# A change to a kernel

A Trainium2 kernel in Tile for eight cores. Each change is traced through the code before it is run; then its result is given, and at the end why.

## The inputs

From the reference program:

~~~python
kernel_name = 'mk_flamingo_gated_d1_seqx_r4_b375f2'
~~~

The reference program's inputs, by name, type and shape, before any split over the cores:

~~~text
x: bfloat16 [4, 512, 512]
ctx_1024: bfloat16 [4, 512, 256]
g_xattn: bfloat16 [1]
g_ffn: bfloat16 [1]
L0_xattn_in_proj_w: bfloat16 [512, 256]
L0_xattn_conv_w: bfloat16 [512, 4]
L0_xattn_conv_b: bfloat16 [512]
L0_xattn_x_proj_w: bfloat16 [48, 512]
L0_xattn_dt_proj_w: bfloat16 [512, 16]
L0_xattn_dt_proj_b: bfloat16 [512]
L0_xattn_A_log: bfloat16 [512, 16]
L0_xattn_D: bfloat16 [512]
L0_ffn_W1: bfloat16 [7, 512, 512]
L0_ffn_Wg: bfloat16 [7, 512, 512]
L0_ffn_W2: bfloat16 [7, 512, 512]
L0_ffn_Ws1: bfloat16 [512, 512]
L0_ffn_Wsg: bfloat16 [512, 512]
L0_ffn_Ws2: bfloat16 [512, 512]
L0_ffn_gate_w: bfloat16 [512, 7]
L0_ffn_gate_b: bfloat16 [7]
L0_ffn_biases: bfloat16 [7]
~~~

## The kernel

This version passes the check below. Parts that the changes do not touch are left out, as marked.

~~~python
import concourse.bass as bass
from concourse import mybir
from concourse.masks import make_identity
from concourse.kernels.custom_comms.mesh import tile_mesh_alltoall_device, tile_mesh_allgather_device
BF = mybir.dt.bfloat16
F32 = mybir.dt.float32
U32 = mybir.dt.uint32
I32 = mybir.dt.int32
ACT = mybir.ActivationFunctionType
ALU = mybir.AluOpType
AX = mybir.AxisListType
GROUPS = [list(range(8))]
B, L, DX, DM, NS, DR = 4, 512, 512, 256, 16, 16
NE = 7
CHUNKS = [(0, 256), (256, 256)]
# ... lines 16 to 18 left out
        "ctx_1024": (("core_b", "hbm"), None, None),
        "L0_xattn_dt_proj_w": ("core_a", None),
        "L0_xattn_dt_proj_b": ("core_a",),
        "L0_xattn_A_log": ("core_a", None),
        "L0_xattn_D": ("core_a",),
    }
def kernel(tc, ins, outs):
    nc = tc.nc
    out = outs[0]
    V, S, G, T = nc.vector, nc.scalar, nc.gpsimd, nc.tensor
    from contextlib import ExitStack
    with ExitStack() as es:
        const = es.enter_context(tc.sbuf_pool(name="const", bufs=1))
        work = es.enter_context(tc.sbuf_pool(name="work", bufs=2))
        dram = es.enter_context(tc.tile_pool(name="dram", bufs=1, space=bass.MemoryType.DRAM))
        psm = es.enter_context(tc.psum_pool(name="psm", bufs=1))
        ssm_sb = tc.sbuf_pool(name="ssm_sb", bufs=1)
        sp = ssm_sb.__enter__()
        S.preload_act_table_set("exp_and_others")
        order = tc.manual_schedule()
        order.__enter__()
        ctx_sb = sp.tile([128, 4, DM], BF, name="ctx_sb")
        w_sb = sp.tile([128, 2, 2, DM], BF, name="w_sb")
        nc.sync.dma_start(out=w_sb[:], in_=ins["L0_xattn_in_proj_w"][:, :].rearrange("(h p t) d -> p h t d", h=2, t=2))
        S.dma_start(out=ctx_sb[:], in_=ins["ctx_1024"][0].rearrange("(t p) d -> p t d", p=128))
        cw_bf = sp.tile([128, 2, 2, 4], BF, name="cw_bf")
        nc.sync.dma_start(out=cw_bf[:], in_=ins["L0_xattn_conv_w"][:, :].rearrange("(h p t) k -> p h t k", h=2, t=2))
        xp_sb = sp.tile([48, 512], BF, name="xp_sb")
        S.dma_start(out=xp_sb[:], in_=ins["L0_xattn_x_proj_w"][:, :])
        cb_row = sp.tile([128, 512], BF, name="cb_row")
        G.memset(cb_row[:], 0.0)
        nc.sync.dma_start(out=cb_row[0:1, :], in_=ins["L0_xattn_conv_b"][:].unsqueeze(0))
        dtw_sb = sp.tile([128, 2, DR], BF, name="dtw_sb")
        S.dma_start(out=dtw_sb[:], in_=ins["L0_xattn_dt_proj_w"][:, :].rearrange("(p t) r -> p t r", t=2))
        dtwT = sp.tile([DR + 1, 128, 2], BF, name="dtwT")
        nc.sync.dma_start(out=dtwT[DR:DR + 1, :, :].rearrange("o p t -> o (p t)"), in_=ins["L0_xattn_dt_proj_b"][:].unsqueeze(0))
        alog = sp.tile([128, 2, NS], BF, name="alog")
        S.dma_start(out=alog[:], in_=ins["L0_xattn_A_log"][:, :].rearrange("(p t) r -> p t r", t=2))
        bias_bc = const.tile([128, 8], BF, name="bias_bc")
        V.memset(bias_bc[:], -1e30)
        ident = const.tile([128, 128], BF, name="ident")
        make_identity(nc, ident[:])
        pidx_i = const.tile([128, 1], I32, name="pidx_i")
        G.iota(pidx_i[:], pattern=[[0, 1]], base=0, channel_multiplier=1)
        pid = nc.sync.partition_id()
        half_v = nc.vector.partition_id() // 4
        G.dma_start(out=bias_bc[:, 0:NE], in_=ins["L0_ffn_biases"][:].unsqueeze(0).broadcast_to([128, NE]))
        g_bf = const.tile([128, 2], BF, name="g_bf")
        G.dma_start(out=g_bf[:, 0:1], in_=ins["g_xattn"][:].unsqueeze(0).broadcast_to([128, 1]))
        G.dma_start(out=g_bf[:, 1:2], in_=ins["g_ffn"][:].unsqueeze(0).broadcast_to([128, 1]))
        D_bf = sp.tile([128, 2], BF, name="D_bf")
        G.dma_start(out=D_bf[:], in_=ins["L0_xattn_D"][:].rearrange("(p t) -> p t", t=2))
        gb_col = const.tile([NE, 1], BF, name="gb_col")
        G.dma_start(out=gb_col[:], in_=ins["L0_ffn_gate_b"][:].unsqueeze(1))
        gw_sb = sp.tile([128, 4, NE], BF, name="gw_sb")
        G.dma_start(out=gw_sb[:], in_=ins["L0_ffn_gate_w"][:, :].rearrange("(k p) e -> p k e", p=128))
        xflat = ins["x"][:, :, :].rearrange("b l d -> (b l) d")
        z_sb = sp.tile([128, 2, 512], BF, name="z_sb")
        nc.sync.dma_start(out=z_sb[:], in_=xflat[bass.ds((pid % 4) * 512 + (pid // 4) * 256, 256), :].rearrange("(p t) d -> p t d", t=2))
        xt_sb = []
        for c, (l0, Lc) in enumerate(CHUNKS):
# ... lines 80 to 84 left out
        w1s, wgs, w2s = [None] * 8, [None] * 8, [None] * 8
# ... lines 86 to 93 left out
        def load_all_weights():
# ... lines 95 to 97 left out
        ssm_ps = tc.psum_pool(name="ssm_ps", bufs=1)
        sps = ssm_ps.__enter__()
        def misc(shape, name, dt=F32, bufs=2):
            return psm.tile(shape, dt, name=name, tag="misc", bufs=bufs)
        mhalf = const.tile([128, 1], F32, name="mhalf")
        V.memset(mhalf[:], -0.5)
        halves = sp.tile([128, 256], BF, name="halves")
        G.memset(halves[:], 0.5)
        xpad = sp.tile([128, 4, 3 + 512], BF, name="xpad")
        V.memset(xpad[:, :, 0:3], 0.0)
        pidx = const.tile([128, 1], F32, name="pidx")
        V.tensor_copy(pidx[:], pidx_i[:])
        I4 = sp.tile([128, 128, 4], BF, name="I4")
        V.tensor_copy(I4[:], ident[:].unsqueeze(2).broadcast_to([128, 128, 4]))
        I16 = sp.tile([128, 128, NS], BF, name="I16")
        G.tensor_copy(I16[:], ident[:].unsqueeze(2).broadcast_to([128, 128, NS]))
        dtlo = []
        for c, (l0, Lc) in enumerate(CHUNKS):
# ... lines 116 to 121 stand in the diff
        for i in range(20):
            T.matmul(wps[:], warm[:], warm[:], start=True, stop=True)
        V.tensor_scalar(cw_bf[:], cw_bf[:], 0.5, None, op0=ALU.mult)
        diagcw = sp.tile([128, 4, 128, 4], BF, name="diagcw", tag="diag", bufs=1)
        def mk_diag(e):
            V.tensor_tensor(diagcw[:, e], I4[:], cw_bf[:, e // 2, e % 2, :].unsqueeze(1).broadcast_to([128, 128, 4]), op=ALU.mult)
        mk_diag(0)
        WT = sp.tile([128, 2, 4, 128], BF, name="WT")
        ctxT = sp.tile([128, 2, 512], BF, name="ctxT")
        for dk in range(2):
            pt = sps.tile([128, 4, 128], BF, name="ptw", tag="dbu", bufs=2)
            for e in range(4):
                T.transpose(pt[:, e, :], w_sb[:, e // 2, e % 2, dk * 128:(dk + 1) * 128], ident[:])
            (S.copy if dk else V.tensor_copy)(WT[:, dk], pt[:])
        for hl_ in range(2):
            pt = misc([128, 2, 2, 128], "pt", BF)
            for q in range(2):
                lt = hl_ * 2 + q
                for dk in range(2):
                    T.transpose(pt[:, dk, q, :], ctx_sb[:, lt, dk * 128:(dk + 1) * 128], ident[:])
# ... lines 142 to 150 stand in the diff
            xips[c, ep] = xp2
        def in_proj_ev(c, ep, cp):
            l0, Lc = CHUNKS[c]
            cp(xpad[:, ep * 2:ep * 2 + 2, 3 + l0:3 + l0 + Lc], xips[c, ep][:])
        zst, zrs = [], []
        def z_stats(t):
            st = work.tile([128, 6], F32, name="st")
# ... lines 158 to 171 stand in the diff
            xc = misc([128, 2, Lc], "xc")
            for q in range(2):
                e = ep * 2 + q
                for k in range(4):
                    T.matmul(xc[:, q, :], diagcw[:, e, :, k], xpad[:, e, l0 + k:l0 + k + Lc], start=(k == 0), stop=False)
                T.matmul(xc[:, q, :], cb_row[:, bass.ds((e // 2) * 256 + e % 2, 128, step=2)], halves[:, 0:Lc], start=False, stop=True)
            xcs[c, ep] = xc
        def conv_th(c, ep):
            xc = xcs[c, ep]
            th = work.tile([128, 2, CHUNKS[c][1]], BF, name="th")
            S.activation(th[:], xc[:], ACT.Tanh)
            xcs[c, ep] = xc, th
        def conv_u(c, ep):
            xc, th = xcs[c, ep]
            V.scalar_tensor_tensor(u[c][:, ep * 2:ep * 2 + 2, :], th[:], 1.0, xc[:], op0=ALU.add, op1=ALU.mult)
        for ep in range(2):
            in_proj_mm(0, ep)
            in_proj_ev(0, ep, S.copy if ep else V.tensor_copy)
        xpT = sp.tile([128, 4, 48], BF, name="xpT")
        xq = sps.tile([128, 4, 48], BF, name="xq", tag="y", bufs=1)
        for e in range(4):
            T.transpose(xq[:, e, :], xp_sb[:, bass.ds((e // 2) * 256 + e % 2, 128, step=2)], ident[0:48, 0:48])
        mk_diag(1)
        conv_mm(0, 0)
        An = sp.tile([128, 2, NS], F32, name="An")
        S.activation(An[:], alog[:], ACT.Exp)
        tg = const.tile([128, 2], F32, name="tg")
        S.activation(tg[:], g_bf[:], ACT.Tanh)
        conv_th(0, 0)
        mk_diag(2)
        mk_diag(3)
        conv_mm(0, 1)
        conv_th(0, 1)
        S.preload_act_table_set("natural_log_exp_and_others")
        V.tensor_copy(xpT[:], xq[:])
# ... lines 207 to 222 stand in the diff
        def xproj_mm(c):
            l0, Lc = CHUNKS[c]
            xd = misc([48, Lc], "xd")
            for e in range(4):
                T.matmul(xd[:], xpT[:, e, :], u[c][:, e, :], start=(e == 0), stop=(e == 3))
            nq = Lc // 128
            bt = misc([128, nq, NS], "bt")
            for q in range(nq):
                for e in range(4):
# ... lines 232 to 238 stand in the diff
            cb_t = sp.tile([128, NS // 2, Lc], BF, name=f"cbc{c}_{i}", tag=f"cbc{(2 * c + i) % 3}", bufs=1)
            nc.sync.dma_start(out=cb_t[:], in_=crows[c][i * 8:(i + 1) * 8, :].unsqueeze(0).broadcast_to([128, NS // 2, Lc]))
            cbc[c].append(cb_t)
        def xproj_bc(c):
            l0, Lc = CHUNKS[c]
            nq = Lc // 128
            bt_sb = sp.tile([128, nq, NS], BF, name=f"BT{c}")
            S.copy(bt_sb[:], bts[c][:])
            BT.append(bt_sb)
            crow = sp.tile([48, Lc], BF, name=f"crow{c}")
            S.copy(crow[32:48, :], xds[c][32:48, :])
            crow_d = dram.tile([NS, Lc], BF, name=f"crow_d{c}")
            nc.sync.dma_start(out=crow_d[:], in_=crow[32:48, :])
            crows.append(crow_d)
            cbc.append([])
            for i in range(2 if c == 0 else 1):
                load_c(c, i)
        def own_u(c):
            o = sp.tile([128, 2, CHUNKS[c][1]], BF, name=f"uo{c}")
            V.tensor_copy(o[:], u[c][:, bass.ds(half_v * 2, 2), :])
            uo.append(o)
        delta, du, duT, dps, xms = [], [], [], [], []
        def dt_mm(c):
            l0, Lc = CHUNKS[c]
            dp = misc([128, 2, Lc], "dp")
            dps.append(dp)
            for t in range(2):
                T.matmul(dp[:, t, :], dtwT[:, :, t], dtlo[c][:], start=True, stop=True)
        def dt_clamp(c):
            l0, Lc = CHUNKS[c]
# ... lines 269 to 285 stand in the diff
        def duT_mm(c, t):
            nq = CHUNKS[c][1] // 128
            tp = misc([128, nq, 128], "tp", BF)
            for q in range(nq):
                T.transpose(tp[:, q, :], du[c][:, t, q * 128:(q + 1) * 128], ident[:])
            tps_[c, t] = tp
        def duT_ev(c, t, cp):
            cp(duT[c][:, :, t, :], tps_[c, t][:])
        def mk_a0(c):
            for t in range(2):
                a = sp.tile([128, NS], BF, name=f"a0_{c}_{t}")
                S.activation(a[:], An[:, t, :], ACT.Exp, scale=delta[c][:, t, 0:1])
                a0[c, t] = a
        db = []
        def alloc_db(c):
            db.append([sp.tile([128, 128, NS], BF, name=f"db{c}_{q}", **(dict(tag="diag", bufs=1) if (c, q) == (1, 0) else {})) for q in range(CHUNKS[c][1] // 128)])
        alloc_db(0)
        def mk_db(c, q, n0, n1, eng):
            eng.tensor_tensor(db[c][q][:, :, n0:n1], I16[:, :, n0:n1], BT[c][:, q, n0:n1].unsqueeze(1).broadcast_to([128, 128, n1 - n0]), op=ALU.mult)
        xproj_mm(0)
        V.tensor_scalar(An[:], An[:], -1.0, None, op0=ALU.mult)
        tgh = const.tile([128, 2], F32, name="tgh")
        V.tensor_scalar(tgh[:], tg[:], 0.5, None, op0=ALU.mult)
        xproj_dtlo(0)
        dt_mm(0)
# ... lines 311 to 321 stand in the diff
        duT_mm(0, 0)
# ... lines 323 to 335 stand in the diff
            S.activation(zt[:], zns[t][:], ACT.Tanh, scale=0.5)
# ... lines 337 to 361 stand in the diff
            for kt in range(4):
                T.transpose(gq[:, kt, :], gw_sb[:, kt, :], ident[:])
            gT = sp.tile([NE, 4, 128], BF, name="gT")
            S.copy(gT[:], gq[:])
            gp = misc([128, 4, NE], "gp")
            for kt in range(4):
                T.matmul(gp[:, kt, :], gT[:, kt, :], sel8[0:NE, 0:NE], start=True, stop=True)
            S.copy(gwp[:], gp[:])
        a0h = {}
        GN = 4
        NG = NS // GN
        groups = [(c, t, g) for c in range(len(CHUNKS)) for t in range(2) for g in range(NG)]
        dAs, pbs, hs, hcs, ys, sends, recvs = {}, {}, {}, {}, {}, {}, {}
# ... lines 375 to 382 stand in the diff
        def mk_dBu(i):
            c, t, g = groups[i]
            Lc = CHUNKS[c][1]
            nq, per_bank = Lc // 128, 512 // Lc
            pb = sps.tile([128, GN, Lc], F32, name="pb", tag="dbu", bufs=2)
            for j in range(GN // per_bank):
                n0 = g * GN + j * per_bank
                js = slice(j * per_bank, (j + 1) * per_bank)
                for q in range(nq):
                    T.matmul(pb[:, js, q * 128:(q + 1) * 128], duT[c][:, q, t, :], db[c][q][:, :, n0:n0 + per_bank].rearrange("p l n -> p n l"),
                             start=(q == 0), stop=(q == nq - 1 and not c), skip_group_check=True)
                if c:
                    T.matmul(pb[:, js, 0:1], ident[:], a0h[c, t][:, n0:n0 + per_bank].unsqueeze(2), start=False, stop=True, skip_group_check=True)
            pbs[i] = pb
        def scan(i):
            c, t, g = groups[i]
            h = sp.tile([128, GN, CHUNKS[c][1]], BF, name="h", bufs=6)
            V.tensor_tensor_scan(h[:].rearrange("p a b -> p (a b)"), dAs[i][:].rearrange("p a b -> p (a b)"),
                                 pbs[i][:].rearrange("p a b -> p (a b)"), 0.0, op0=ALU.mult, op1=ALU.add)
            hs[i] = h
        def mk_hc(i):
# ... lines 404 to 410 stand in the diff
            gs = slice(g * GN, (g + 1) * GN)
            if (c + 1, t) not in a0h:
                a0h[c + 1, t] = const.tile([128, NS], BF, name=f"a0h{c}_{t}")
            G.tensor_tensor(a0h[c + 1, t][:, gs], a0[c + 1, t][:, gs], hs[i][:, :, CHUNKS[c][1] - 1], op=ALU.mult)
        def mk_y(i):
            c, t, g = groups[i]
            Lc = CHUNKS[c][1]
            if g == 0:
                ys[c, t] = sps.tile([128, Lc], F32, name="y", tag="y", bufs=1)
                T.matmul(ys[c, t][:], diagD[:, t, :], uo[c][:, t, :], start=True, stop=False)
            for j in range(GN):
                T.matmul(ys[c, t][:], ident[:], hcs[i][:, j, :], start=False, stop=(g == NG - 1 and j == GN - 1))
        def mk_send(c, t):
            l0, Lc = CHUNKS[c]
            if t == 0:
                sends[c] = const.tile([128, 8, 2, Lc // 8], BF, name=f"send{c}")
            V.scalar_tensor_tensor(sends[c][:, :, t, :], ys[c, t][:].rearrange("p (s l) -> p s l", s=8), tgh[:, 0:1],
                                   sz[:, t, l0:l0 + Lc].rearrange("p (s l) -> p s l", s=8), op0=ALU.mult, op1=ALU.mult)
# ... lines 429 to 432 left out
        x1s, xnT, wbc, outp = {}, {}, {}, {}
        def route_steps(c):
            l0, Lc = CHUNKS[c]
            n = Lc // 8
            tk = 4 * n
            st_ = {}
            def r0():
                recv = recvs[c]
                rv = work.tile([128, 2, 2, 4, n], BF, name="rv")
                for h in range(2):
                    V.tensor_copy(rv[:, h], recv[:, h * 4:(h + 1) * 4].rearrange("p b t l -> p t b l"))
                xp_ = misc([tk, 512], "x1p")
                T.matmul(xp_[:], ident[0:tk, 0:tk], xt_sb[c][:], start=True, stop=False, skip_group_check=True)
                for kt in range(4):
                    T.matmul(xp_[:, bass.ds((kt // 2) * 256 + kt % 2, 128, step=2)], rv[:, kt // 2, kt % 2].rearrange("p b l -> p (b l)"), ident[:], start=False, stop=(kt == 3), skip_group_check=True)
                st_["xp"] = xp_
            def r1():
                st = work.tile([tk, 6], F32, name="st2")
                V.bn_stats(st[:], st_["xp"][:])
                x1 = const.tile([tk, 512], F32, name=f"x1{c}")
                S.copy(x1[:], st_["xp"][:])
                x1s[c] = x1
                st_["st"] = st
            def r2():
                mv = work.tile([tk, 2], F32, name="mv2")
                V.bn_aggr(mv[:], st_["st"][:])
                ve = work.tile([tk, 1], F32, name="ve")
                V.tensor_scalar(ve[:], mv[:, 1:2], 1e-5, None, op0=ALU.add)
# ... lines 461 to 469 stand in the diff
                st_["xnp"] = xnp
# ... lines 471 to 476 stand in the diff
                T.matmul(lg[:], gb_col[:].broadcast_to([NE, tk]), sel8[0:NE, 0:NE], start=False, stop=True)
                xnT[c] = xn
                st_["lg"] = lg
            def r5():
                lg = st_["lg"]
                mx = work.tile([tk, 1], F32, name="mx")
                V.tensor_reduce(mx[:], lg[:], axis=AX.X, op=ALU.max, negate=True)
                pe = work.tile([tk, 8], F32, name="pe")
                G.memset(pe[:], 0.0)
                ps_ = work.tile([tk, 1], F32, name="psx")
                S.activation(pe[:, 0:NE], lg[:], ACT.Exp, bias=mx[:], accum_out=ps_[:])
                st_["pe"], st_["ps"] = pe, ps_
            def r6():
                pe = st_["pe"]
                rp = work.tile([tk, 1], F32, name="rp")
                V.reciprocal(rp[:], st_["ps"][:])
                bi = work.tile([tk, 8], F32, name="bi")
                V.scalar_tensor_tensor(bi[:], pe[:], rp[:], bsort[0:tk, :], op0=ALU.mult, op1=ALU.add)
                b8 = work.tile([tk, 8], F32, name="b8")
                V.max(b8[:], bi[:])
                wm = work.tile([tk, 8], F32, name="wm")
                ws = work.tile([tk, 1], F32, name="ws")
                V.scalar_tensor_tensor(wm[:], bi[:], b8[:, 2:3], pe[:], op0=ALU.is_ge, op1=ALU.mult, accum_out=ws[:])
# ... lines 500 to 513 stand in the diff
                else:
                    outp[c] = sps.tile([tk, 512], F32, name=f"outp{c}", tag="y", bufs=1)
            return [r0, r1, r2, r3, r4, r5, r6]
# ... lines 517 to 544 stand in the diff
                T.matmul(outp[c][:], hids[c, s][:, ht, :], w2s[s][:, ht, :], start=(first and ht == 0), stop=False, skip_group_check=True)
        def finish(c, tail):
# ... lines 547 to 589 stand in the diff
            if 0 <= i + LB < n_g and i + LB >= 0:
# ... lines 591 to 599 stand in the diff
                c, t, g = groups[k]
                if g == NG - 1:
# ... lines 602 to 623 stand in the diff
        def optional(c, s):
            if s >= NE:
                return
            with tc.If(nact > s):
                ex_xw(c, s, V)
                ex_mm(c, s)
                ex_act(c, s)
                ex_dve(c, s)
                ex_w2(c, s, False)
                optional(c, s + 1)
        with tc.sbuf_pool(name="tail_sb", bufs=1) as tail:
            nact_s = nc.sync.value_load(nact_i[0:1, 0:1], min_val=3, max_val=7)
            for s in range(NR, NE):
                load_routed(s, tail, cond=nact_s > s, bounds_check="skip_entire_dma")
# ... lines 638 to 653 stand in the diff
        ssm_ps.__exit__(None, None, None)
~~~

## The check

Each version is built for the chip and then run in the instruction-level simulator with its race detector on. The run must end, and the outputs must be finite and agree with the reference within bounds. A version can fail by a data race, a semaphore race, a deadlock, NaN or inf, wrong values, a read of memory that it has not written, or a refusal by the build. The simulator fills memory that was never written with NaN and refuses most reads of bytes that still belong to an earlier tile. Tile gives a tile its slot at its first write; tiles of one tag take their slots in the order in which the code first writes them, while other ready work may be reordered; a deadlock over slots is found when the kernel is built.

## Change 1, to the kernel above

~~~diff
--- before.py
+++ after.py
@@ -116,6 +116,16 @@
             dl = sp.tile([DR + 1, Lc], BF, name=f"dtlo{c}")
             G.memset(dl[:], 1.0)
             dtlo.append(dl)
+        dA_bufs = []
+        for i in range(5):
+            d = sp.tile([128, 4, 256], F32, name=f"dA{i}")
+            G.memset(d[:, :, 0:1], 0.0)
+            dA_bufs.append(d)
+        diagD = sp.tile([128, 2, 128], BF, name="diagD")
+        Dv = sp.tile([128, 2], F32, name="Dv")
+        G.tensor_copy(Dv[:], D_bf[:])
+        for t in range(2):
+            G.tensor_scalar(diagD[:, t, :], ident[:], Dv[:, t:t + 1], None, op0=ALU.mult)
         warm = sp.tile([128, 128], BF, name="warm")
         V.memset(warm[:], 0.0)
         wps = misc([128, 128], "wps")
@@ -142,9 +152,9 @@
             (S.copy if hl_ else V.tensor_copy)(ctxT[:, :, hl_ * 256:hl_ * 256 + 256], pt[:].rearrange("p a b c -> p a (b c)"))
         u = [sp.tile([128, 4, Lc], BF, name=f"u{c}") for c, (l0, Lc) in enumerate(CHUNKS)]
         xips = {}
-        def in_proj_mm(c, ep):
-            l0, Lc = CHUNKS[c]
-            xp2 = sps.tile([128, 2, Lc], F32, name="xip", tag="dbu", bufs=2)
+        def in_proj_mm(c, ep, **kw):
+            l0, Lc = CHUNKS[c]
+            xp2 = sps.tile([128, 2, Lc], F32, name="xip", **(kw or dict(tag="dbu", bufs=2)))
             for q in range(2):
                 for dk in range(2):
                     T.matmul(xp2[:, q, :], WT[:, dk, ep * 2 + q, :], ctxT[:, dk, l0:l0 + Lc], start=(dk == 0), stop=(dk == 1))
@@ -158,14 +168,25 @@
             V.bn_stats(st[:], z_sb[:, t, :])
             zst.append(st)
         def z_rstd():
+            mvs, ves = [], []
             for t in range(2):
-                mv = work.tile([128, 2], F32, name="mv")
-                V.bn_aggr(mv[:], zst[t][:])
-                ve = work.tile([128, 1], F32, name="zve")
-                V.tensor_scalar(ve[:], mv[:, 1:2], 1e-5, None, op0=ALU.add)
+                mvs.append(work.tile([128, 2], F32, name="mv"))
+                ves.append(work.tile([128, 1], F32, name="zve"))
+            for t in range(2):
+                V.bn_aggr(mvs[t][:], zst[t][:])
+            V.max(bsort[:], bias_bc[:])
+            for t in range(2):
+                V.tensor_scalar(ves[t][:], mvs[t][:, 1:2], 1e-5, None, op0=ALU.add)
+            for t in range(2):
                 rs = work.tile([128, 1], F32, name="rs")
-                G.tensor_tensor(rs[:], ve[:], mhalf[:], op=ALU.pow)
-                zrs.append((mv, rs))
+                G.tensor_tensor(rs[:], ves[t][:], mhalf[:], op=ALU.pow)
+                zrs.append((mvs[t], rs))
+            V.max_index(bidx[:], bsort[:], bias_bc[:])
+            V.tensor_scalar(thr[:], bsort[:, 2:3], -1.001, None, op0=ALU.add)
+            V.tensor_copy(bidx_f[:], bidx[:])
+            V.tensor_scalar(cand[:], bsort[:], thr[:], 0.0, op0=ALU.is_ge, op1=ALU.add, accum_out=nact_f[:])
+            V.tensor_scalar(sel8[:], bidx_f[0:8, :], pidx[0:8, :], None, op0=ALU.is_equal)
+            V.tensor_copy(nact_i[:], nact_f[:])
         xcs = {}
         def conv_mm(c, ep):
             l0, Lc = CHUNKS[c]
@@ -207,16 +228,22 @@
         dq = sps.tile([DR, 2, 128], BF, name="dq", tag="y", bufs=1)
         for t in range(2):
             T.transpose(dq[:, t, :], dtw_sb[:, t, :], ident[:])
-        for ep in range(2):
-            in_proj_mm(1, ep)
+        in_proj_mm(1, 0)
+        in_proj_ev(1, 0, S.copy)
         z_stats(0)
         conv_u(0, 0)
+        V.tensor_copy(dtwT[0:DR, :, :].rearrange("r p t -> r t p"), dq[:])
+        in_proj_mm(1, 1, tag="y", bufs=1)
         z_stats(1)
-        V.tensor_copy(dtwT[0:DR, :, :].rearrange("r p t -> r t p"), dq[:])
         conv_u(0, 1)
-        z_rstd()
         bsort = const.tile([128, 8], BF, name="bsort")
         bidx = const.tile([128, 8], U32, name="bidx")
+        thr = const.tile([128, 1], F32, name="thr")
+        cand = const.tile([128, 8], F32, name="cand")
+        nact_f = const.tile([128, 1], F32, name="nact_f")
+        nact_i = const.tile([128, 1], I32, name="nact_i")
+        bidx_f = const.tile([128, 8], F32, name="bidx_f")
+        sel8 = const.tile([8, 8], BF, name="sel8")
         uo, cbc, BT = [], [], []
         a0 = {}
         xds, bts = {}, {}
@@ -232,7 +259,7 @@
                     T.matmul(bt[:, q, :], u[c][:, e, q * 128:(q + 1) * 128], xpT[:, e, 16:32], start=(e == 0), stop=(e == 3))
             xds[c], bts[c] = xd, bt
         def xproj_dtlo(c):
-            V.tensor_copy(dtlo[c][0:DR, :], xds[c][0:DR, :])
+            (S.copy if c else V.tensor_copy)(dtlo[c][0:DR, :], xds[c][0:DR, :])
         crows = []
         def load_c(c, i):
             Lc = CHUNKS[c][1]
@@ -269,17 +296,15 @@
             xm = sp.tile([128, 2, Lc], F32, name=f"delta{c}")
             xms.append(xm)
             delta.append(xm)
-            for t in range(2):
-                V.tensor_scalar(xm[:, t, :], dps[c][:, t, :], 30.0, None, op0=ALU.min)
             du.append(sp.tile([128, 2, Lc], BF, name=f"du{c}"))
             duT.append(sp.tile([128, Lc // 128, 2, 128], BF, name=f"duT{c}"))
         def soft_act(c):
             for t in range(2):
-                S.activation(xms[c][:, t, :], xms[c][:, t, :], ACT.Exp)
-            for t in range(2):
+                S.activation(xms[c][:, t, :], dps[c][:, t, :], ACT.Abs)
+                S.activation(xms[c][:, t, :], xms[c][:, t, :], ACT.Exp, scale=-1.0)
                 S.activation(xms[c][:, t, :], xms[c][:, t, :], ACT.Ln, bias=1.0)
         def soft_max(c, t):
-            V.tensor_tensor(delta[c][:, t, :], dps[c][:, t, :], xms[c][:, t, :], op=ALU.max)
+            V.scalar_tensor_tensor(delta[c][:, t, :], dps[c][:, t, :], 0.0, xms[c][:, t, :], op0=ALU.max, op1=ALU.add)
         def mk_du(c, t, eng):
             eng.tensor_tensor(du[c][:, t, :], delta[c][:, t, :], uo[c][:, t, :], op=ALU.mult)
         tps_ = {}
@@ -311,11 +336,10 @@
         xproj_bc(0)
         own_u(0)
         dt_clamp(0)
-        in_proj_ev(1, 0, S.copy)
+        z_rstd()
         for g in range(4):
             mk_db(0, 1, 4 * g, 4 * g + 4, G)
         mk_db(0, 0, 0, 4, V)
-        in_proj_ev(1, 1, V.tensor_copy)
         soft_act(0)
         soft_max(0, 0)
         mk_du(0, 0, V)
@@ -323,13 +347,14 @@
         soft_max(0, 1)
         duT_ev(0, 0, V.tensor_copy)
         mk_du(0, 1, V)
-        duT_mm(0, 1)
         sz = sp.tile([128, 2, 512], BF, name="sz")
         zns, zts = [], []
         def sz_norm(t):
             mv, rs = zrs[t]
+            nb = work.tile([128, 1], F32, name="nb")
+            V.scalar_tensor_tensor(nb[:], mv[:, 0:1], -1.0, rs[:], op0=ALU.mult, op1=ALU.mult)
             zn = work.tile([128, 512], BF, name="zn")
-            V.tensor_scalar(zn[:], z_sb[:, t, :], mv[:, 0:1], rs[:], op0=ALU.subtract, op1=ALU.mult)
+            S.activation(zn[:], z_sb[:, t, :], ACT.Identity, scale=rs[:], bias=nb[:])
             zns.append(zn)
         def sz_th(t):
             zt = work.tile([128, 512], BF, name="zt")
@@ -337,25 +362,6 @@
             zts.append(zt)
         def sz_mul(t):
             V.scalar_tensor_tensor(sz[:, t, :], zts[t][:], 1.0, zns[t][:], op0=ALU.add, op1=ALU.mult)
-        diagD = sp.tile([128, 2, 128], BF, name="diagD")
-        def make_route_consts():
-            Dv = const.tile([128, 2], F32, name="Dv")
-            G.tensor_copy(Dv[:], D_bf[:])
-            for t in range(2):
-                G.tensor_scalar(diagD[:, t, :], ident[:], Dv[:, t:t + 1], None, op0=ALU.mult)
-        make_route_consts()
-        thr = const.tile([128, 1], F32, name="thr")
-        cand = const.tile([128, 8], F32, name="cand")
-        nact_f = const.tile([128, 1], F32, name="nact_f")
-        nact_i = const.tile([128, 1], I32, name="nact_i")
-        bidx_f = const.tile([128, 8], F32, name="bidx_f")
-        sel8 = const.tile([8, 8], BF, name="sel8")
-        def make_order():
-            V.tensor_scalar(thr[:], bsort[:, 2:3], -1.001, None, op0=ALU.add)
-            V.tensor_scalar(cand[:], bsort[:], thr[:], 0.0, op0=ALU.is_ge, op1=ALU.add, accum_out=nact_f[:])
-            V.tensor_copy(nact_i[:], nact_f[:])
-            V.tensor_copy(bidx_f[:], bidx[:])
-            V.tensor_scalar(sel8[:], bidx_f[0:8, :], pidx[0:8, :], None, op0=ALU.is_equal)
         gwp = const.tile([128, 4, NE], BF, name="gwp")
         def make_gate():
             gq = misc([NE, 4, 128], "gq", BF)
@@ -375,8 +381,7 @@
         def mk_dA(i):
             c, t, g = groups[i]
             Lc = CHUNKS[c][1]
-            dA = sp.tile([128, GN, Lc], F32, name="dA", bufs=5)
-            G.memset(dA[:, :, 0:1], 0.0)
+            dA = dA_bufs[i % 5]
             for j in range(GN):
                 S.activation(dA[:, j, 1:Lc], delta[c][:, t, 1:Lc], ACT.Exp, scale=An[:, t, g * GN + j:g * GN + j + 1])
             dAs[i] = dA
@@ -404,7 +409,7 @@
             c, t, g = groups[i]
             gs = slice(g * GN, (g + 1) * GN)
             hc = sp.tile([128, GN, CHUNKS[c][1]], BF, name="hc", bufs=3)
-            G.tensor_tensor(hc[:], hs[i][:], cbc[c][g * GN // 8][:, (g * GN) % 8:(g * GN) % 8 + GN, :], op=ALU.mult)
+            (V if i == len(groups) - 1 else G).tensor_tensor(hc[:], hs[i][:], cbc[c][g * GN // 8][:, (g * GN) % 8:(g * GN) % 8 + GN, :], op=ALU.mult)
             hcs[i] = hc
         def carry(i):
             c, t, g = groups[i]
@@ -461,9 +466,14 @@
                 r = work.tile([tk, 1], F32, name="r")
                 G.tensor_tensor(r[:], ve[:], mhalf[0:tk, 0:1], op=ALU.pow)
                 st_["mv"], st_["r"] = mv, r
-            def r3():
-                xr = work.tile([tk, 512], BF, name="xr")
-                V.tensor_scalar(xr[:], x1s[c][:], st_["mv"][:, 0:1], st_["r"][:], op0=ALU.subtract, op1=ALU.mult)
+            def r3(part=None):
+                if part is not True:
+                    xr = work.tile([tk, 512], BF, name="xr")
+                    V.tensor_scalar(xr[:], x1s[c][:], st_["mv"][:, 0:1], st_["r"][:], op0=ALU.subtract, op1=ALU.mult)
+                    st_["xr"] = xr
+                    if part is False:
+                        return
+                xr = st_["xr"]
                 xnp = misc([128, 4, tk], "xnp", BF)
                 for kt in range(4):
                     T.transpose(xnp[:, kt, :], xr[:, kt * 128:(kt + 1) * 128], ident[0:tk, 0:tk])
@@ -471,6 +481,9 @@
             def r4():
                 xn = const.tile([128, 4, tk], BF, name=f"xnT{c}")
                 S.copy(xn[:], st_["xnp"][:])
+                xw = const.tile([128, 4, tk], BF, name="xw", tag="xw", bufs=3)
+                S.activation(xw[:], st_["xnp"][:], ACT.Copy, scale=tgh[:, 1:2])
+                xws[c, 7] = xw
                 lg = misc([tk, NE], "lg")
                 for kt in range(4):
                     T.matmul(lg[:], xn[:, kt, :], gwp[:, kt, :], start=(kt == 0), stop=False)
@@ -500,14 +513,13 @@
                 V.reciprocal(ws[:], ws[:])
                 wf = work.tile([tk, 8], BF, name="wf")
                 V.tensor_scalar(wf[:], wm[:], ws[:], tgh[0:tk, 1:2], op0=ALU.mult, op1=ALU.mult)
-                V.tensor_copy(wf[:, 7:8], tgh[0:tk, 1:2])
                 wb = const.tile([128, 8, tk], BF, name=f"wbc{c}")
-                for q in (1, 0):
+                for q in (0, 1):
                     wbp = misc([128, 4, tk], "wbp")
-                    for j in range(4):
+                    for j in range(4 - q):
                         s = q * 4 + j
                         T.matmul(wbp[:, j, :], wf[:, s:s + 1].broadcast_to([tk, 128]), ident[0:tk, 0:tk], start=True, stop=True)
-                    S.copy(wb[:, q * 4:(q + 1) * 4, :], wbp[:])
+                    S.copy(wb[:, q * 4:q * 4 + 4 - q, :], wbp[:, 0:4 - q, :])
                 wbc[c] = wb
                 if c == 0:
                     outp[c] = psm.tile([tk, 512], F32, name=f"outp{c}", tag=f"outp{c}", bufs=1)
@@ -517,28 +529,34 @@
         xws, hpss, ths, hids = {}, {}, {}, {}
         def ex_xw(c, s, eng):
             tk = CHUNKS[c][1] // 2
-            xw = const.tile([128, 4, tk], BF, name="xw", tag="xw", bufs=2)
+            xw = const.tile([128, 4, tk], BF, name="xw", tag="xw", bufs=3)
             eng.tensor_tensor(xw[:], xnT[c][:], wbc[c][:, s, :].unsqueeze(1).broadcast_to([128, 4, tk]), op=ALU.mult)
             xws[c, s] = xw
-        def ex_mm(c, s):
+        def ex_mm(c, s, i=None):
             tk = CHUNKS[c][1] // 2
-            hps = sps.tile([128, 2, 4, tk], F32, name="hps", tag="dbu", bufs=2)
-            for i, (w, xx) in enumerate(((w1s, xnT[c]), (wgs, xws[c, s]))):
+            if not i:
+                if (c, s) == (1, 7):
+                    hpss[c, s] = [misc([128, 4, tk], f"hps_{q}")[:] for q in range(2)]
+                else:
+                    hp = sps.tile([128, 2, 4, tk], F32, name="hps", tag="dbu", bufs=2)
+                    hpss[c, s] = [hp[:, q] for q in range(2)]
+            hps = hpss[c, s]
+            for i_ in ((0, 1) if i is None else (i,)):
+                w, xx = ((w1s, xnT[c]), (wgs, xws.get((c, s))))[i_]
                 for ht in range(4):
                     for kt in range(4):
-                        T.matmul(hps[:, i, ht, :], w[s][:, kt, ht * 128:(ht + 1) * 128], xx[:, kt, :], start=(kt == 0), stop=(kt == 3))
-            hpss[c, s] = hps
+                        T.matmul(hps[i_][:, ht, :], w[s][:, kt, ht * 128:(ht + 1) * 128], xx[:, kt, :], start=(kt == 0), stop=(kt == 3))
         def ex_act(c, s):
             tk = CHUNKS[c][1] // 2
             th = const.tile([128, 4, tk], BF, name="eth", tag="eth", bufs=2)
-            S.activation(th[:], hpss[c, s][:, 0], ACT.Tanh, scale=0.5)
+            S.activation(th[:], hpss[c, s][0], ACT.Tanh, scale=0.5)
             ths[c, s] = th
         def ex_dve(c, s):
             tk = CHUNKS[c][1] // 2
             sl = const.tile([128, 4, tk], BF, name="esl", tag="esl", bufs=2)
-            V.scalar_tensor_tensor(sl[:], ths[c, s][:], 1.0, hpss[c, s][:, 0], op0=ALU.add, op1=ALU.mult)
+            V.scalar_tensor_tensor(sl[:], ths[c, s][:], 1.0, hpss[c, s][0], op0=ALU.add, op1=ALU.mult)
             hid = const.tile([128, 4, tk], BF, name="hid", tag="hid", bufs=2)
-            V.tensor_tensor(hid[:], sl[:], hpss[c, s][:, 1], op=ALU.mult)
+            V.tensor_tensor(hid[:], sl[:], hpss[c, s][1], op=ALU.mult)
             hids[c, s] = hid
         def ex_w2(c, s, first):
             for ht in range(4):
@@ -547,43 +565,44 @@
             l0, Lc = CHUNKS[c]
             n = Lc // 8
             tk = 4 * n
-            ob = tail.tile([tk, 512], BF, name=f"ob{c}")
-            V.tensor_tensor(ob[:], outp[c][:], x1s[c][:], op=ALU.add)
-            ev = tail.tile([tk, 8, 512], BF, name=f"every{c}")
-            tile_mesh_allgather_device(tc, ev[:], ob[:], "R p f -> S p R f", replica_groups=GROUPS)
-            for b in range(4):
-                eng = nc.sync if b % 2 else nc.scalar
-                eng.dma_start(out=out[b, l0:l0 + Lc, :].rearrange("(r j) d -> j r d", r=8), in_=ev[b * n:(b + 1) * n])
-        def sort_bias():
-            V.max_with_indices(bsort[:], bidx[:], bias_bc[:])
-            make_order()
+            for q in range(2):
+                qs = slice(q * 256, (q + 1) * 256)
+                ob = tail.tile([tk, 256], BF, name=f"ob{c}_{q}")
+                V.tensor_tensor(ob[:], outp[c][:, qs], x1s[c][:, qs], op=ALU.add)
+                ev = tail.tile([tk, 8, 256], BF, name=f"every{c}_{q}")
+                tile_mesh_allgather_device(tc, ev[:], ob[:], "R p f -> S p R f", replica_groups=GROUPS)
+                for b in range(4):
+                    eng = nc.sync if b % 2 else nc.scalar
+                    eng.dma_start(out=out[b, l0:l0 + Lc, qs].rearrange("(r j) d -> j r d", r=8), in_=ev[b * n:(b + 1) * n])
         R0, R1 = route_steps(0), route_steps(1)
         L0 = [7] + list(range(NR))
         extra = {
-            -1: [lambda: duT_ev(0, 1, S.copy), lambda: mk_db(0, 0, 4, 8, V)],
-            0: [lambda: mk_db(0, 0, 8, 16, V), lambda: conv_mm(1, 0), lambda: S.preload_act_table_set("exp_and_others"), lambda: conv_th(1, 0),
-                lambda: sz_norm(0), sort_bias, load_all_weights],
-            1: [lambda: conv_u(1, 0), lambda: sz_norm(1), lambda: conv_mm(1, 1), lambda: conv_th(1, 1), lambda: sz_th(0), lambda: sz_th(1),
+            -1: [lambda: duT_mm(0, 1), lambda: mk_db(0, 0, 4, 8, V), lambda: duT_ev(0, 1, S.copy)],
+            0: [lambda: mk_db(0, 0, 8, 16, V), lambda: in_proj_ev(1, 1, S.copy), lambda: conv_mm(1, 0), lambda: S.preload_act_table_set("exp_and_others"),
+                lambda: conv_th(1, 0), lambda: sz_norm(0), lambda: sz_norm(1), load_all_weights],
+            1: [lambda: conv_u(1, 0), lambda: conv_mm(1, 1), lambda: conv_th(1, 1), lambda: sz_th(0), lambda: sz_th(1),
                 lambda: S.preload_act_table_set("natural_log_exp_and_others")],
             2: [lambda: conv_u(1, 1), lambda: xproj_mm(1), lambda: sz_mul(0)],
-            3: [lambda: xproj_dtlo(1), lambda: dt_mm(1), lambda: xproj_bc(1), lambda: own_u(1), lambda: sz_mul(1)],
-            4: [lambda: dt_clamp(1), lambda: soft_act(1)],
-            5: [lambda: soft_max(1, 0), lambda: mk_du(1, 0, V), lambda: duT_mm(1, 0), lambda: soft_max(1, 1), lambda: mk_du(1, 1, V), lambda: duT_mm(1, 1),
-                lambda: duT_ev(1, 0, S.copy), lambda: duT_ev(1, 1, S.copy), lambda: mk_a0(1), lambda: S.preload_act_table_set("exp_and_others"),
-                lambda: [carry(j) for j in range(6)]],
-            6: [lambda: load_c(1, 1), lambda: alloc_db(1), lambda: mk_db(1, 0, 0, 8, V), lambda: mk_db(1, 1, 0, 8, V)],
+            3: [lambda: xproj_dtlo(1), lambda: xproj_bc(1), lambda: dt_mm(1), lambda: own_u(1), lambda: sz_mul(1)],
+            4: [lambda: dt_clamp(1), lambda: soft_act(1), lambda: alloc_db(1), lambda: mk_db(1, 1, 0, 8, V)],
+            5: [lambda: soft_max(1, 0), lambda: mk_du(1, 0, G), lambda: soft_max(1, 1), lambda: mk_du(1, 1, G), lambda: mk_a0(1),
+                lambda: S.preload_act_table_set("exp_and_others"), lambda: [carry(j) for j in range(6)]],
+            6: [lambda: duT_mm(1, 0), lambda: duT_mm(1, 1), lambda: duT_ev(1, 0, S.copy), lambda: duT_ev(1, 1, S.copy), lambda: load_c(1, 1),
+                lambda: mk_db(1, 0, 0, 8, V)],
             7: [lambda: mk_db(1, 0, 8, 16, V), lambda: mk_db(1, 1, 8, 16, V)],
             8: [make_gate],
-            11: [R0[0]],
-            12: [R0[1], R0[2]],
-            13: [R0[3], R0[4]],
-            14: [R0[5]],
-            15: [R0[6], lambda: ex_xw(0, 7, V), lambda: ex_mm(0, 7)],
+            10: [R0[0]],
+            11: [R0[1], R0[2]],
+            12: [R0[3], R0[4]],
+            13: [R0[5]],
+            14: [R0[6]],
+            15: [lambda: ex_xw(0, 0, V), lambda: ex_mm(0, 7, 0)],
+            16: [lambda: ex_act(0, 7)],
         }
         LA, LB, LY = 3, 1, 2
         n_g = len(groups)
         nA = 0
-        for i in range(-LA, n_g + LY + 1):
+        for i in range(-LA, n_g + LY):
             while nA < n_g and nA <= i + LA and groups[nA][0] < len(delta) and (groups[nA][0] == 0 or i >= 6):
                 mk_dA(nA)
                 nA += 1
@@ -591,9 +610,6 @@
                 mk_dBu(i + LB)
             if 0 <= i < n_g:
                 scan(i)
-                mk_hc(i)
-                if groups[i][0] + 1 < len(CHUNKS) and (groups[i][0] + 1, groups[i][1]) in a0:
-                    carry(i)
             k = i - LY
             if 0 <= k < n_g:
                 mk_y(k)
@@ -602,22 +618,49 @@
                     mk_send(c, t)
                     if t == 1:
                         a2a(c)
+            if 0 <= i < n_g:
+                mk_hc(i)
+                if groups[i][0] + 1 < len(CHUNKS) and (groups[i][0] + 1, groups[i][1]) in a0:
+                    carry(i)
             for f in extra.get(i, ()):
                 f()
-        moe = [(0, s) for s in L0]
-        ins_ = {1: [R1[0]], 2: [R1[1], R1[2]], 3: [R1[3], R1[4]], 4: [R1[5], R1[6]]}
-        for j, (c, s) in enumerate(moe):
-            if j:
-                ex_mm(c, s)
-            if j + 1 < len(moe):
-                ex_xw(c, moe[j + 1][1], V if j == 0 else G)
-            ex_act(c, s)
-            ex_dve(c, s)
-            if j:
-                ex_w2(c, moe[j - 1][1], j == 1)
-            for f in ins_.get(j, ()):
-                f()
-        ex_w2(0, L0[-1], False)
+        r0, r1, r2, r3, r4, r5, r6 = R1
+        ex_mm(0, 7, 1)
+        ex_xw(0, 1, G)
+        ex_mm(0, 0, 0)
+        ex_mm(0, 0, 1)
+        ex_act(0, 0)
+        ex_dve(0, 7)
+        ex_xw(0, 2, G)
+        ex_w2(0, 7, True)
+        ex_dve(0, 0)
+        r0()
+        ex_mm(0, 1, 0)
+        ex_mm(0, 1, 1)
+        ex_act(0, 1)
+        ex_w2(0, 0, False)
+        r1()
+        r2()
+        ex_dve(0, 1)
+        ex_xw(0, 3, G)
+        ex_mm(0, 2, 0)
+        ex_mm(0, 2, 1)
+        ex_act(0, 2)
+        r3(False)
+        ex_w2(0, 1, False)
+        r3(True)
+        r4()
+        ex_dve(0, 2)
+        ex_mm(0, 3, 0)
+        ex_mm(0, 3, 1)
+        r5()
+        ex_act(0, 3)
+        ex_w2(0, 2, False)
+        r6()
+        ex_mm(1, 7, 0)
+        ex_dve(0, 3)
+        ex_act(1, 7)
+        ex_w2(0, 3, False)
         order.__exit__(None, None, None)
         nact = nc.values_load(nact_i[0:1, 0:1], min_val=3, max_val=7)
         ssm_sb.__exit__(None, None, None)
@@ -638,16 +681,16 @@
             optional(0, NR)
             finish(0, tail)
             with tc.manual_schedule():
-                moe = [(1, s) for s in L0]
-                ex_xw(1, moe[0][1], V)
-                for j, (c, s) in enumerate(moe):
-                    ex_mm(c, s)
-                    if j + 1 < len(moe):
-                        ex_xw(c, moe[j + 1][1], V if j == 0 else G)
-                    ex_act(c, s)
-                    ex_dve(c, s)
+                ex_xw(1, 0, V)
+                ex_mm(1, 7, 1)
+                for j, s in enumerate(L0):
                     if j:
-                        ex_w2(c, moe[j - 1][1], j == 1)
+                        ex_mm(1, s)
+                        ex_act(1, s)
+                        ex_w2(1, L0[j - 1], j == 1)
+                    ex_dve(1, s)
+                    if j + 2 < len(L0):
+                        ex_xw(1, L0[j + 2], G)
                 ex_w2(1, L0[-1], False)
             optional(1, NR)
             finish(1, tail)
~~~

### Trace

1. Hunks in order.
- Setup: five fixed `dA{i}` buffers with column 0 zeroed once; `diagD`, `Dv` moved early into `sp`.
- `in_proj_mm` takes `**kw`; `xip` for (1,1) goes to tag `y`.
- `z_rstd` absorbs the bias sort and order constants.
- `in_proj_ev(1,0)` moves earlier; `xproj_dtlo(1)` moves to Scalar.
- Softplus loses the clamp and becomes max(x,0)+ln(1+exp(-|x|)).
- `sz_norm` uses Identity with scale and bias; `mk_dA` indexes `dA_bufs[i % 5]`; the last `hc` runs on Vector.
- `r3` is split; `r4` writes `xw` for expert 7; `wb` column 7 is no longer written; `xw` has 3 bufs.
- `ex_mm` halves; (1,7) uses two `misc` tiles; `finish` halves its columns; `extra`, loop end and the expert sequences are reordered.

2. `dA` buffers. `G.memset(d[:, :, 0:1], 0.0)` writes column 0; `mk_dA` writes `1:Lc`, and both chunks have Lc = 256, so all 256 columns are covered. Nothing else writes column 0 and `scan` only reads. With LA = 3, the trip at i = 6 makes 8 and 9, in buffers 3 and 4, last read by scans 3 and 4. In steady state buffer (i+3)%5 was read by scan i-2, earlier in the code. Footprint is 5 × 4 KiB, as before.

3. `diagD`. `D_bf` is filled by the Pool-queue DMA written before the new `G.tensor_copy(Dv[:], D_bf[:])`. Operands are all SBUF, legal for GpSimd. First reader is `mk_y(0)` at i = 2.

4. Tag `y`, one slot: `xq`, `dq`, `xip`(1,1), the four `ys`, then `outp1`. `V.tensor_copy(xpT...)` drains `xq`; `V.tensor_copy(dtwT[0:DR...], dq[:])` now stands before `in_proj_mm(1, 1, tag="y", bufs=1)`. `xip` is 2·256·4 = 2048 bytes, one bank. Is it drained before `ys[0,0]`? `in_proj_ev(1,1,S.copy)` is in extra 0, `mk_y(0)` at i = 2. Yes. `xip`(1,0) in `dbu` is drained at once, before `pb0` and `pb1`.

5. Does the early `in_proj_ev(1,0)` disturb `conv_mm(0,*)`? It writes `xpad` columns 259 to 514; chunk 0 reads up to column 258. Disjoint. `conv_mm(1,1)` runs in extra 1, after the copy in extra 0.

6. `z_rstd` is called after `dt_clamp(0)`; `bsort`, `bidx`, `thr`, `cand`, `sel8` are created earlier, and `pidx` earlier still, so each closure name is bound. `V.max` precedes `V.max_index`; `thr` follows `bsort`; `bidx_f` precedes `sel8`; `nact_f` precedes `nact_i`. The two `mv` and two `zve` tiles fit bufs = 2. `sel8` is first read in `make_gate` at i = 8. The bias `nb` is -mean·rstd, so Identity gives (z-mean)·rstd, the former value.

7. Softplus. `Abs` from `dps` fills `xms`; `Exp` with scale -1 gives exp(-|x|), at most 1; `Ln` with bias 1 is finite; `soft_max` adds max(x,0). No overflow is possible without the clamp. The output aliases `in1` element for element, and only `dps` is a PSUM input on Vector. Extra 1 ends with the natural-log preload, ahead of extra 4.

8. `misc`, two slots. In extra 3 `xproj_dtlo(1)` and `xproj_bc(1)` read `xd` and `bt` before `dt_mm(1)` writes `dp`. `soft_max` in extra 5 finishes `dp`; `duT_mm(1,0)` and `(1,1)` in extra 6 take both slots and are copied out there. In routing, `xp` is read by `r1`, `xnp` by `r4`, `lg` by `r5`, the two `wbp` by `r6`. `hps_0` is next; `hps_1` is first written in the tail and finds the other slot free.

9. Scan inputs. `mk_dBu(0)` at i = -1 reads `duT` t = 0 and `db` n 0:4, both ready. `mk_dBu(1)` at i = 0 uses n 4:8 of extra -1; `mk_dBu(2)` uses extra 0; `mk_dBu(4)` at i = 3 reads t = 1, copied in extra -1. `mk_dBu(8)` at i = 7 reads `duT[1]` and `db` from extras 4 and 6, and `a0h` from the `carry(0..5)` loop in extra 5. `h` has six slots; h6 is written at i = 6, after those carries. Extra 7 supplies n 8:16 before `mk_dBu(10)` at i = 9.

10. `db1_0` shares `diag` with `diagcw`, whose last read is `conv_mm(1,1)` in extra 1; its first write is extra 6. The early `mk_db(1,1,...)` uses its own tag, and `BT[1]` exists since extra 3. `load_c(1,1)` reuses `cbc0`, last read for chunk 0 by `mk_hc(5)`, before extra 6.

11. `mk_hc` now follows `mk_y(i-2)`. With three `hc` slots, hc(i) reuses hc(i-3), read at trip i-1. The range ends at i = 17, so k reaches 15: the last `mk_y`, `mk_send` and `a2a(1)` still run.

12. Is unwritten `wb[:, 7]` read? `ex_xw` is called only with s from 0 to 6. Expert 7 gets `xws[c, 7]` in `r4` as xn·`tgh[:,1:2]`, the same factor. The copies cover 0:4 and 4:7. Scalar may read PSUM and take a [128,1] scale, as the Trainium skill states for ScalarE activations.

13. `dbu` in the expert sequence: (0,7) replaces a scanned `pb`, then (0,0). (0,1) follows `ex_dve(0,7)`, (0,2) follows `ex_dve(0,0)`, (0,3) follows `ex_dve(0,1)`. `ex_mm(...,1)` skips allocation because `not i` is false and finds `hpss` set. Each half is 4·128·4 = 2048 bytes, one bank, so Tanh on half 0 and matmuls on half 1 use different banks. The Trainium skill's PSUM page makes same-bank, same-quadrant access the collision.

14. `hid`, two slots: dve(0,1) follows w2(0,7); dve(0,2) follows w2(0,0); dve(0,3) follows w2(0,1). `eth`: act(0,3) follows dve(0,1), act(1,7) follows dve(0,2). `xw`: (0,2) follows the read of (0,7); (0,3) that of (0,0); (1,7) that of (0,1).

15. `xw`(1,7), `eth`(1,7) and `hps_0` stay live across `optional(0, NR)`. Can the optional experts starve? `xw` leaves two slots and `eth` one. Each optional expert runs mm, act and dve before the next is entered, so its own slots come back, and slots are taken from a free pool. A strict rotation would instead put `eth`(0,5) on the slot of (1,7), whose reader comes later. The free-pool allocation closes it. The tail then holds (1,7), (1,0), (1,1) in three `xw` slots, and (1,2) follows `ex_mm(1,0)`.

16. NR is left out. The explicit list 7,0,1,2,3 matches `L0` only for NR = 4; no printed line contradicts that.

17. `finish`: `ob` [tk,256] and `ev` [tk,8,256] per half have distinct names; the output slice [n,8,256] matches. Total bytes equal the former ones. Four allgathers replace two; the helper body is not printed. `const` grows by one 1 KiB `xw` slot.

18. Forecast: no printed access precedes its writer, and no needed slot depends on its own waiter. The riskiest new access is the expert-7 state carried across the conditional blocks; it closes on free-pool slots and on `ex_dve(c, s)` preceding `optional(c, s + 1)`. The remaining doubt is the repeated allgather. A pass is expected.

Verdict before the run: it passes the check (chance of passing: 83 in 100).

### Result

The version deadlocked.

~~~text
concourse.bass_interp.DeadlockException: Deadlock detected!
Tile eth_1416 (needed by I-1380, BassTileConditionalBlock from kernel.py::670) is waiting for a slot of tag 'eth' (without tag= or offset=, a tile's tag is its name) of pool 'const' (bufs=2); only 1 of that tag's slots is held (by eth_1301), but this control-flow block can't start until as many are free as its body uses.
If the tiles on a line above must be live at the same time, raise bufs= for their tag or give some of them another tag.
Core 0, ins I-1519, InstTensorTensor from kernel.py::571 deadlocked waiting for instruction I-1517, InstMatmult from kernel.py::563 to complete in instruction I-1519
Core 0, ins I-1519, InstTensorTensor from kernel.py::571 deadlocked waiting for instruction I-1425, InstMatmult from kernel.py::563 to complete in instruction I-1519
Core 0, ins I-1525, InstRemoteDMABroadcastHostgenTriggerAnt from custom_comms/mesh.py::144 deadlocked waiting for instruction I-1519, InstTensorTensor from kernel.py::571 to complete in instruction I-1525
Core 0, ins I-1526, InstRemoteWaitInc from custom_comms/mesh.py::156 deadlocked waiting for instruction I-1525, InstRemoteDMABroadcastHostgenTriggerAnt from custom_comms/mesh.py::144 to complete in instruction I-1526
Core 0, ins I-1527, InstDMACopy from kernel.py::576 deadlocked waiting for instruction I-1526, InstRemoteWaitInc from custom_comms/mesh.py::156 to complete in instruction I-1527
Core 0, ins I-1528, InstDMACopy from kernel.py::576 deadlocked waiting for instruction I-1526, InstRemoteWaitInc from custom_comms/mesh.py::156 to complete in instruction I-1528
Core 0, ins I-1532, InstTensorTensor from concourse/kern
~~~

## Trying a fix

The message says that a conditional block needs `eth` slots for `eth_1416`, while `eth_1301` holds one of the two, and that the block starts only when as many are free as its body uses. The change put `ex_act(1, 7)` before `optional(0, NR)`, but its reader, `ex_dve(1, 7)`, comes after the block. So one slot can never be freed first, and the block's demand for two is not met. The later lines, cut at the end, are its followers. The early activation must stay but hold no slot of a tag that the block draws on. `xw`(1,7) makes the same slip: three slots with one held leave two for up to three optional experts. Separate tags cure both. `work`'s `th` slots, also 1 KiB, are free after `conv_u(1, 1)`.

~~~diff
--- before.py
+++ after.py
@@ -482,5 +482,5 @@
                 xn = const.tile([128, 4, tk], BF, name=f"xnT{c}")
                 S.copy(xn[:], st_["xnp"][:])
-                xw = const.tile([128, 4, tk], BF, name="xw", tag="xw", bufs=3)
+                xw = const.tile([128, 4, tk], BF, name="xw7", tag="xw7", bufs=1)
                 S.activation(xw[:], st_["xnp"][:], ACT.Copy, scale=tgh[:, 1:2])
                 xws[c, 7] = xw
@@ -530,5 +530,5 @@
         def ex_xw(c, s, eng):
             tk = CHUNKS[c][1] // 2
-            xw = const.tile([128, 4, tk], BF, name="xw", tag="xw", bufs=3)
+            xw = const.tile([128, 4, tk], BF, name="xw", tag="xw", bufs=2)
             eng.tensor_tensor(xw[:], xnT[c][:], wbc[c][:, s, :].unsqueeze(1).broadcast_to([128, 4, tk]), op=ALU.mult)
             xws[c, s] = xw
@@ -549,5 +549,6 @@
         def ex_act(c, s):
             tk = CHUNKS[c][1] // 2
-            th = const.tile([128, 4, tk], BF, name="eth", tag="eth", bufs=2)
+            pool, tag = (work, "th") if (c, s) == (1, 7) else (const, "eth")
+            th = pool.tile([128, 4, tk], BF, name="eth", tag=tag, bufs=2)
             S.activation(th[:], hpss[c, s][0], ACT.Tanh, scale=0.5)
             ths[c, s] = th
~~~

All `eth` and `xw` slots are now free when `optional(0, NR)` starts, however many its body uses. `xw7` needs one slot, because `ex_mm(0, 7, 1)` reads the first tile before `r4` writes the second. Two `xw` slots suffice: (0,2) follows the matmuls of (0,0), (1,2) those of (1,0). The byte total is unchanged. What remains is a fault behind the first one, such as `hps_0` held across the block or the four allgathers. Chance of passing: 77 in 100.

The patched version passed the check.

The run confirms that with `eth`(1,7) in `th` and expert 7's `xw` under `xw7` the kernel builds and passes; it was not run on a chip. The patch cures the fault and gives up no part of the change. That `xw` made "the same slip" is not shown: the message names only `eth`, the `xw` split was not tested alone, and "up to three optional experts" rests on NR, which is left out.

## Why change 1 failed

The rule that decides the case comes from the message: a conditional block claims its body's slots as a whole, before it starts, so a tile that waits for a reader behind the block takes a slot out of that claim. Before the change these lines were safe because each `ex_act` had its `ex_dve` on the same side of every `optional` block.

On a chip. The build stops while the instructions are being ordered, so no program exists and nothing reaches a chip.

The trace in hindsight. Step 15 went wrong. It asked the right question, "Can the optional experts starve?", and then closed it with "Each optional expert runs mm, act and dve before the next is entered, so its own slots come back, and slots are taken from a free pool." That assumed the block can start with slots for one expert at a time, and no line supports it.

The printed code nests `optional(c, s + 1)` inside `with tc.If(nact > s)`, and Tile schedules a conditional's contents as one discrete unit. A two-slot tag with one tile held across the block was therefore the thing to count. The step treated strict rotation as the only danger.

Step 18 repeats the error by resting the pass on free-pool slots and on `ex_dve(c, s)` preceding `optional(c, s + 1)`. Its claim that "no needed slot depends on its own waiter" does not hold for `eth`. The doubt it kept, over the allgather, did not bear on this failure. `hps_0` also stays live across the block, but on `misc`, a tag the block does not use; the patched version keeps it.

To carry over. When a change moves a tile's first write ahead of a `tc.If` block that does not itself use the tile, and its reader has to stay after the block, count the slots of its tag that the whole nested body uses; if the held tile leaves fewer free than that, the block cannot start.
